# A change to a kernel

A Trainium2 kernel in raw Bass. Each change is traced through the code before it is run; then its result is given, and at the end why.

## The inputs

From the reference program:

~~~python
kernel_name = 'mk_decoder_postln_d4_seqx_r8_f991a1'
~~~

The reference program's inputs, by name, type and shape:

~~~text
x: float32 [4, 512, 128]
ctx_1024: float32 [4, 154, 128]
mask_BxSxS2_fk1: float32 [4, 512, 154]
L0_attn_Wq: float32 [128, 128]
L0_attn_bq: float32 [128]
L0_attn_Wk: float32 [128, 128]
L0_attn_bk: float32 [128]
L0_attn_Wv: float32 [128, 128]
L0_attn_bv: float32 [128]
L0_attn_dist_emb: float32 [255, 8]
L0_attn_Wo: float32 [128, 128]
L0_attn_bo: float32 [128]
L0_attn_ln_gamma: float32 [128]
L0_attn_ln_beta: float32 [128]
L0_xattn_w_q: float32 [16, 128, 64]
L0_xattn_w_k: float32 [16, 128, 64]
L0_xattn_w_v: float32 [16, 128, 64]
L0_xattn_w_o: float32 [16, 64, 128]
L0_ffn_w1: float32 [512, 128]
L0_ffn_conv_w: float32 [512, 1, 3]
L0_ffn_conv_b: float32 [512]
L0_ffn_w2: float32 [128, 512]
L1_attn_W_Q: float32 [512, 128]
L1_attn_W_K: float32 [512, 128]
L1_attn_W_V: float32 [512, 128]
L1_attn_W_g_w: float32 [512, 128]
L1_attn_W_g_b: float32 [512]
L1_attn_W_O: float32 [128, 512]
L1_attn_decay_log: float32 [8]
L1_xattn_Wq: float32 [128, 128]
L1_xattn_bq: float32 [128]
L1_xattn_Wk: float32 [128, 128]
L1_xattn_bk: float32 [128]
L1_xattn_Wv: float32 [128, 128]
L1_xattn_bv: float32 [128]
L1_ffn_router_w: float32 [8, 128]
L1_ffn_experts_bias: float32 [8]
L1_ffn_w1: float32 [8, 128, 256]
L1_ffn_w3: float32 [8, 128, 256]
L1_ffn_w2: float32 [8, 256, 128]
L1_ffn_sw1: float32 [1, 128, 256]
L1_ffn_sw3: float32 [1, 128, 256]
L1_ffn_sw2: float32 [1, 256, 128]
L2_attn_W_qkv: float32 [128, 384]
L2_attn_b_qkv: float32 [384]
L2_attn_W_out: float32 [128, 128]
L2_attn_b_out: float32 [128]
L2_xattn_Wq_c: float32 [128, 128]
L2_xattn_bq_c: float32 [128]
L2_xattn_Wk_s: float32 [128, 128]
L2_xattn_bk_s: float32 [128]
L2_xattn_Wv_s: float32 [128, 128]
L2_xattn_bv_s: float32 [128]
L2_xattn_Wq_s: float32 [128, 128]
L2_xattn_bq_s: float32 [128]
L2_xattn_Wk_c: float32 [128, 128]
L2_xattn_bk_c: float32 [128]
L2_xattn_Wv_c: float32 [128, 128]
L2_xattn_bv_c: float32 [128]
L2_xattn_Wg: float32 [128, 256]
L2_xattn_bg: float32 [128]
L2_ffn_Wg: float32 [128, 8]
L2_ffn_W1: float32 [8, 128, 256]
L2_ffn_W2: float32 [8, 256, 128]
L3_attn_Wqkv: float32 [128, 384]
L3_attn_Wo: float32 [128, 128]
L3_ffn_wg: float32 [32, 128]
L3_ffn_w1: float32 [32, 128, 128]
L3_ffn_w2: float32 [32, 128, 128]
L3_ffn_w3: float32 [32, 128, 128]
L3_ffn_sw1: float32 [128, 128]
L3_ffn_sw2: float32 [128, 128]
L3_ffn_sw3: float32 [128, 128]
~~~

## The kernel

This version passes the check below. Parts that the changes do not touch are left out, as marked.

~~~python
from contextlib import ExitStack, contextmanager
import concourse.bass as bass
from concourse import mybir
F32 = mybir.dt.float32
BF16 = mybir.dt.bfloat16
I32 = mybir.dt.int32
ALU = mybir.AluOpType
ACT = mybir.ActivationFunctionType
AX = mybir.AxisListType
P = 128
BATCH = 4
SEQ = 512
# ... lines 13 to 21 left out
    def __init__(self, eng, sem, done=0):
        self.eng, self.sem, self.done, self.n = eng, sem, done, 0
# ... lines 24 to 30 left out
    def sem(name):
        sems.append(nc.alloc_semaphore(name))
        return sems[-1]
# ... lines 34 to 36 left out
def add_and_norm(nc, k, name):
    with layer(nc) as sem, nc.Block() as block:
        added = sem(name + "_added")
        counted = sem(name + "_counted")
# ... lines 41 to 83 left out
        def _(act):
            for b in range(BATCH):
                act.wait_ge(x_turned, b + 1)
                nc.scalar.copy(k.xT[:, b * SEQ:(b + 1) * SEQ], k.ps[:, b, :])
# ... lines 88 to 96 left out
def experts(nc, k, name, n, weights, gated_unit, func, scratch):
    cols = 384 if gated_unit else 256
    with layer(nc) as sem, nc.Block() as block:
# ... lines 100 to 106 left out
        w = scratch[:, 0:2 * cols].rearrange("p (s c) -> p s c", s=2)
# ... lines 108 to 112 left out
        def _(sp):
            def load(e, s, again=True):
                if again:
                    sp.wait_ge(y_summed, 4 * e - 2)
                sp.dma_start(w[:, s:s + 1, :], weights[bass.ds(e, 1), :, :].rearrange("e p c -> p e c")).then_inc(slot_loaded[s], 16)
# ... lines 118 to 125 left out
        def _(pe):
            def up(u, c, s, first_wait):
# ... lines 128 to 130 left out
                xc = k.xT[:, c * SEQ:(c + 1) * SEQ]
# ... lines 132 to 135 left out
            def down(u, c, s):
                pe.wait_ge(hidden_ready, u + 3)
                pe.wait_ge(y_added, u + 1)
                for t in range(TPB):
                    mm = nc.tensor.matmul(k.ps[:, 4 + c % 2, t * P:(t + 1) * P], hidden[:, c % 2, t * P:(t + 1) * P], w[:, s, cols - P:cols], start=True, stop=True)
# ... lines 141 to 150 left out
                if i + 1 < 4 * rest:
                    s, c = divmod(i + 1, 4)
                    up(8 * pairs + i + 1, c, s, 16 * (pairs + 1))
                down(8 * pairs + i, i % 4, i // 4)
        @block.scalar
        def _(act):
            def chunk(u, c):
                act.wait_ge(up_ready, u + 1)
                if gated_unit:
                    act.wait_ge(hidden_ready, u + 1)
                    nc.scalar.activation(acted[:, c % 2, :], k.ps[:, c % 2, :], func).then_inc(act_ready, 1)
                else:
                    act.wait_ge(y_summed, u + 1)
                    nc.scalar.activation(hidden[:, c % 2, :], k.ps[:, c % 2, :], func).then_inc(hidden_ready, 1)
            act.sem_inc(hidden_ready, 2)
            with act.Fori(0, pairs) as j:
                for i in range(8):
                    chunk(8 * j + i, i % 4)
            for i in range(4 * rest):
                chunk(8 * pairs + i, i % 4)
        @block.vector
        def _(dve):
            def gate(u, c):
                if gated_unit:
                    dve.wait_ge(act_ready, u + 1)
                    dve.wait_ge(y_summed, u + 1)
                    nc.vector.tensor_tensor(hidden[:, c % 2, :], acted[:, c % 2, :], k.ps[:, 2 + c % 2, :], ALU.mult).then_inc(hidden_ready, 1)
            def add(u, e, c):
                dve.wait_ge(y_summed, u + 3)
                for t in range(TPB):
                    row = c * TPB + t
                    ins = nc.vector.scalar_tensor_tensor(out=k.y[:, row, :], in0=k.ps[:, 4 + c % 2, t * P:(t + 1) * P],
                                                         scalar=k.gates[:, row, bass.ds(e, 1)], in1=k.y[:, row, :],
                                                         op0=ALU.mult, op1=ALU.add)
                ins.then_inc(y_added, 1)
            dve.sem_inc(y_added, 2)
            nc.vector.memset(k.y[:], 0.0).then_inc(y_cleared, 1)
            gate(0, 0)
            with dve.Fori(0, pairs) as j:
                for i in range(8):
                    gate(8 * j + i + 1, (i + 1) % 4)
                    add(8 * j + i, 2 * j + i // 4, i % 4)
            for i in range(4 * rest):
                if i + 1 < 4 * rest:
                    gate(8 * pairs + i + 1, (i + 1) % 4)
                add(8 * pairs + i, 2 * pairs + i // 4, i % 4)
def l0_attn(nc, k):
    H, HD, HG, NI = 16, 8, 8, 16
    RB = SEQ // NI
    LB = P // NI
    NB = RB // 4
    NG = H // HG
    REL = SEQ - NI + P
    SCALE = HD ** -0.5
    at = [0]
    def take(n):
        at[0] += n
        return k.scratch[:, at[0] - n:at[0]]
    w = take(4 * DIM)
    qrep, krep = (take(H * P).rearrange("p (h c) -> p h c", h=H) for _ in range(2))
    repb = take(2 * H)
    cols = take(3)
    rows = take(3 * DIM).rearrange("p (n d) -> p n d", n=3)
    diag = take(NI)
    rel_q, rel_k = take(1024), take(1024)
    rel_t = take(REL)
    qT, kT = take(BATCH * SEQ), take(BATCH * SEQ)
    vT = take(2 * SEQ).rearrange("p (n l) -> p n l", n=2)
    v9 = take(TILES * H * 9).rearrange("p (t h d) -> p t h d", t=TILES, h=H)
    v_b = take(TPB * H * 9).rearrange("p (t h d) -> p t h d", t=TPB, h=H)
    kexp = take(H * SEQ).rearrange("p (g n h i) -> p g n h i", g=NG, n=RB, h=HG)
    qexp = take(HG * P).rearrange("p (n i h) -> p n i h", n=LB, h=HG)
    qhead = take(HG * P).rearrange("p (n i h) -> p n i h", n=LB, h=HG)
    a_rows = take(4 * SEQ).rearrange("p (n r) -> p n r", n=4)
    score = take(H * SEQ).rearrange("p (g h r) -> p g h r", g=NG, h=HG)
    probs = take(HG * SEQ).rearrange("p (h r) -> p h r", h=HG)
    probsT = take(2 * SEQ).rearrange("p (n r) -> p n r", n=2)
    top = take(H).rearrange("p (g h) -> p g h", g=NG)
    rinv = take(HG)
    assert at[0] <= SCRATCH, at[0]
# ... lines 231 to 236 stand in the diff
        proj_copied = sem("l0a_proj_copied")
        v_staged = sem("l0a_v_staged")
        v_turned = sem("l0a_v_turned")
        v_copied = sem("l0a_v_copied")
        kexp_ready = sem("l0a_kexp_ready")
        kexp_taken = sem("l0a_kexp_taken")
        qexp_ready = sem("l0a_qexp_ready")
        qexp_taken = sem("l0a_qexp_taken")
        qhead_ready = sem("l0a_qhead_ready")
        rel_ready = sem("l0a_rel_ready")
        a_ready = sem("l0a_a_ready")
        a_copied = sem("l0a_a_copied")
        a_moved = [sem(f"l0a_a_moved{n}") for n in range(4)]
        b_ready = sem("l0a_b_ready")
        b_added = sem("l0a_b_added")
        dve_step = sem("l0a_dve_step")
        max_ready = sem("l0a_max_ready")
        probs_ready = sem("l0a_probs_ready")
        probs_turned = sem("l0a_probs_turned")
        turned_copied = sem("l0a_turned_copied")
        heads_summed = sem("l0a_heads_summed")
        rinv_ready = sem("l0a_rinv_ready")
        o_ready = sem("l0a_o_ready")
        o_turned = sem("l0a_o_turned")
        oT_copied = sem("l0a_oT_copied")
        y_ready = sem("l0a_y_ready")
        UNITS = NG * TPB
        TURN_AT = (3, 4, 6, 7, 8, 10, 12, 13)
        LAST = BATCH * UNITS
# ... lines 266 to 272 stand in the diff
            with sp.Fori(0, BATCH * TPB) as tile:
                for hg in range(NG):
                    for n in range(LB):
                        sp.wait_ge(a_copied, tile * (NG * LB) + hg * LB + n + 8)
                        if n == 0:
                            sp.wait_ge(probs_ready, tile * (NG * LB) + hg * LB + n + 8)
                        sp.dma_start(score[n * NI:(n + 1) * NI, hg, :, :], a_rows[:, n % 4, :]).then_inc(a_moved[n % 4], 16)
        @block.tensor
        def _(pe):
            pe.sem_inc(b_ready, 1)
            pe.sem_inc(probs_turned, HG)
            pe.sem_inc(heads_summed, HG)
            pe.wait_ge(ones_set, 1)
            def spread_q(tile, hg, it, half):
                pe.wait_ge(qexp_taken, it * 2 + half + 1)
# ... lines 288 to 296 stand in the diff
                    pe.wait_ge(qexp_taken, it * 2 + 3)
                    pe.wait_ge(qhead_ready, it + 1)
                nc.tensor.matmul(k.ps[:, n % 2, :], qhead[:, n, :, :], kT[:, bass.ds(b * SEQ, SEQ)], start=True, stop=False)
                nc.tensor.matmul(k.ps[:, n % 2, :], qexp[:, n, :, :], rel_q[:, bass.ds(t * (-P) + (511 - n * NI), SEQ)], start=False, stop=True).then_inc(a_ready, 1)
            def last_term(tile, hg, base, g):
                pe.wait_ge(b_added, base + g + 1)
                if g == 0:
                    pe.wait_ge(rel_ready, tile + 1)
                for n in range(4):
                    r = 4 * g + n
                    mm = nc.tensor.matmul(k.ps[:, 2 + g % 2, n * P:(n + 1) * P], rel_t[:, (RB - 1 - r) * NI:(RB - 1 - r) * NI + P], kexp[:, hg, r, :, :], start=True, stop=True)
                mm.then_inc(b_ready, 1)
            def turn(base, h):
                pe.wait_ge(probs_ready, base + h + HG + 1)
                pe.wait_ge(turned_copied, base + h - 1)
                for r in range(TPB):
                    mm = nc.tensor.transpose(k.ps[:, 4 + h % 2, r * P:(r + 1) * P], probs[:, h, r * P:(r + 1) * P], k.ident[:])
                mm.then_inc(probs_turned, 1)
            def sum_head(hg, it, base, h):
                pe.wait_ge(turned_copied, base + h + 1)
                if h == 0:
                    pe.wait_ge(o_ready, it)
                for r in range(TPB):
                    mm = nc.tensor.matmul(k.ps[:, 6, h * 9:h * 9 + 9], probsT[:, h % 2, r * P:(r + 1) * P], v_b[:, r, hg * HG + h, :], start=(r == 0), stop=(r == TPB - 1))
                mm.then_inc(heads_summed, 1)
            def unit(b, t, hg, before=True, following=True, k_of=None, v_first=False):
                tile = b * TPB + t
                it = tile * NG + hg
                base = it * HG
                for s in range(16):
                    if s < 8:
                        rows_of(b, t, it, base, s)
                    else:
                        last_term(tile, hg, base, s - 8)
                    if following and s in (8, 9):
                        if k_of is not None and s == 8:
                            pe.wait_ge(kexp_taken, k_of[0] * H + (k_of[1] * HG + 7))
                        spread_q(tile + hg, 1 - hg, it + 1, s - 8)
                    if k_of is not None and s in SPREAD_K_AT:
                        if s == 11:
                            pe.wait_ge(qexp_taken, it * 2 + 5)
                        spread_k(*k_of, SPREAD_K_AT.index(s))
                    if before and s in TURN_AT:
                        turn(base, TURN_AT.index(s))
                    if before and s - 2 in TURN_AT:
                        if s == TURN_AT[0] + 2 and v_first:
                            pe.wait_ge(v_staged, b + 1)
                        sum_head(1 - hg, it, base, TURN_AT.index(s - 2))
# ... lines 345 to 351 stand in the diff
                        mm = nc.tensor.matmul(k.ps[:, b % 2 * 4 + n, :], w[:, n * DIM:(n + 1) * DIM], k.xT[:, b * SEQ:(b + 1) * SEQ], start=True, stop=True)
                    mm.then_inc(proj_ready, 1)
                if b:
                    pe.wait_ge(proj_copied, b)
                    for t in range(TPB):
# ... lines 357 to 367 stand in the diff
                unit(b, 0, 1, v_first=True)
                unit(b, 1, 0)
                with pe.Fori(1, TPB - 1) as t:
                    unit(b, t, 1)
                    unit(b, t + 1, 0)
                unit(b, TPB - 1, 1, k_of=(b + 1, 0))
                unit(b + 1, 0, 0, k_of=(b + 1, 1))
            b = BATCH - 1
            unit(b, 0, 1, v_first=True)
            unit(b, 1, 0)
            with pe.Fori(1, TPB - 1) as t:
                unit(b, t, 1)
                unit(b, t + 1, 0)
            unit(b, TPB - 1, 1, following=False)
            for h in range(HG):
                turn(LAST * HG, h)
                if h:
                    sum_head(1, LAST, LAST * HG, h - 1)
            sum_head(1, LAST, LAST * HG, HG - 1)
            pe.wait_ge(o_ready, LAST + 1)
            for b in range(BATCH):
                for t in range(TPB):
                    mm = nc.tensor.transpose(k.ps[:, b, t * P:(t + 1) * P], o[:, b * TPB + t, :], k.ident[:])
                mm.then_inc(o_turned, 1)
            for b in range(BATCH):
                pe.wait_ge(oT_copied, b + 1)
                for t in range(TPB):
                    mm = nc.tensor.matmul(k.ps[:, 4 + b, t * P:(t + 1) * P], oT[:, (b * TPB + t) * P:(b * TPB + t + 1) * P], w[:, 3 * DIM:4 * DIM], start=True, stop=True)
                mm.then_inc(y_ready, 1)
        @block.gpsimd
        def _(pool):
            nc.gpsimd.memset(v9[:, :, :, 8:9], 1.0).then_inc(ones_set, 1)
            def mask_q(at, hg):
                nc.gpsimd.tensor_tensor(qhead, qT[:, bass.ds(at, P)].rearrange("p (n i) -> p n i", i=NI).unsqueeze(3).to_broadcast([P, LB, NI, HG]),
                                        k.headmask[:, hg * HG:(hg + 1) * HG].unsqueeze(1).unsqueeze(1).to_broadcast([P, LB, NI, HG]), ALU.mult).then_inc(qhead_ready, 1)
            def window(t):
                nc.gpsimd.tensor_tensor(rel_t, rel_k[:, bass.ds(t * P + NI - 1, REL)], k.ones[:, 0:1].to_broadcast([P, REL]), ALU.mult).then_inc(rel_ready, 1)
            def stage_v(tile):
                nc.gpsimd.tensor_tensor(v_b.rearrange("p t h d -> p (t h d)"), v9[:, bass.ds(tile, TPB), :, :].rearrange("p t h d -> p (t h d)"), k.ones[:, 0:1].to_broadcast([P, TPB * H * 9]), ALU.mult).then_inc(v_staged, 1)
            def first_of_tile(tile):
                pool.wait_ge(a_ready, tile * (NG * LB) + LB)
                mask_q(tile * P, 1)
            def second_of_tile(tile, next_t):
                pool.wait_ge(a_ready, tile * (NG * LB) + 2 * LB)
                mask_q(tile * P + P, 0)
                pool.wait_ge(b_ready, tile * (NG * HG) + 2 * HG + 1)
                window(next_t)
            pool.wait_ge(proj_copied, BATCH)
            mask_q(0, 0)
            window(0)
            pool.wait_ge(v_copied, BATCH)
            stage_v(0)
            first_of_tile(0)
            with pool.Fori(0, BATCH - 1) as b:
                with pool.Fori(0, TPB - 1) as t:
                    second_of_tile(b * TPB + t, t + 1)
                    first_of_tile(b * TPB + t + 1)
                end = (b + 1) * TPB
                second_of_tile(end - 1, 0)
                first_of_tile(end)
                pool.wait_ge(heads_summed, end * (NG * HG) + HG)
                stage_v(end)
            with pool.Fori(0, TPB - 1) as t:
                second_of_tile(t + (BATCH - 1) * TPB, t + 1)
                first_of_tile(t + ((BATCH - 1) * TPB + 1))
        @block.scalar
# ... lines 434 to 440 stand in the diff
                    act.wait_ge(a_moved[n], b32)
                if n >= 4:
                    act.wait_ge(a_moved[n % 4], b32 + 16)
                nc.scalar.copy(a_rows[:, n % 4, :], k.ps[:, n % 2, :]).then_inc(a_copied, 1)
            def exp_head(hg, it, base, h):
                if h % 4 == 0:
                    act.wait_ge(max_ready, it * 2 + h // 4 - 1)
                act.wait_ge(probs_turned, base + h - HG + 1)
                nc.scalar.activation(probs[:, h, :], score[:, hg, h, :], ACT.Exp, bias=top[:, hg, h:h + 1], scale=SCALE).then_inc(probs_ready, 1)
            def unit(tile, hg, scores=True, before=True):
                it = tile * NG + hg
                base, b32 = it * HG, it * 32
                exps_first = (0, 0, 2, 5, 8, 8, 8, 8)
                h = 0
                for n in range(LB):
                    while before and h < exps_first[n]:
                        exp_head(1 - hg, it, base, h)
                        h += 1
                    if scores:
                        copy_rows(base, b32, n, before)
            for b in range(BATCH):
                act.wait_ge(proj_ready, b + 1)
                if b >= 2:
                    act.wait_ge(v_turned, b - 1)
                for n, t in enumerate((qT[:, b * SEQ:(b + 1) * SEQ], kT[:, b * SEQ:(b + 1) * SEQ], vT[:, b % 2, :])):
                    ins = nc.scalar.activation(t, k.ps[:, b % 2 * 4 + n, :], ACT.Identity, bias=cols[:, n:n + 1])
                ins.then_inc(proj_copied, 1)
                act.wait_ge(v_turned, b + 1)
                nc.scalar.copy(v9[:, b * TPB:(b + 1) * TPB, :, 0:8], k.ps[:, b % 2 * 4 + 3, :].rearrange("p (t h d) -> p t h d", t=TPB, h=H)).then_inc(v_copied, 1)
            unit(0, 0, before=False)
            with act.Fori(0, TILES - 1) as tile:
                unit(tile, 1)
                unit(tile + 1, 0)
            unit(TILES - 1, 1)
            unit(TILES, 0, scores=False)
            for b in range(BATCH):
                act.wait_ge(o_turned, b + 1)
                nc.scalar.copy(oT[:, b * SEQ:(b + 1) * SEQ], k.ps[:, b, :]).then_inc(oT_copied, 1)
        @block.vector
        def _(dve):
            dve.sem_inc(kexp_taken, 1)
            dve.sem_inc(qexp_taken, 1)
# ... lines 483 to 489 stand in the diff
                    ins = nc.vector.scalar_tensor_tensor(out=qexp[:, :, :, h], in0=k.ps[:, 7, (h % 4) * P:(h % 4 + 1) * P].rearrange("p (n i) -> p n i", i=NI),
                                                         scalar=repb[:, hg * HG + h:hg * HG + h + 1], in1=diag.unsqueeze(1).to_broadcast([P, LB, NI]), op0=ALU.add, op1=ALU.mult)
                ins.then_inc(qexp_taken, 1)
            def add_last(hg, it, base, g):
                dve.wait_ge(b_ready, base + g + 2)
                if g == 0:
                    for n in range(4):
                        dve.wait_ge(a_moved[n], it * 32 + 32)
                part = score[:, hg, :, g * 4 * NI:(g + 1) * 4 * NI].rearrange("p h (n j) -> p n h j", n=4)
                nc.vector.tensor_tensor(part, k.ps[:, 2 + g % 2, :].rearrange("p (n h j) -> p n h j", n=4, h=HG), part, ALU.add).then_inc(b_added, 1)
            def find_max(hg, it, base):
                dve.wait_ge(b_added, base + HG + 2)
                for half in range(2):
                    part = top[:, hg, half * 4:half * 4 + 4]
                    nc.vector.tensor_reduce(part, score[:, hg, half * 4:half * 4 + 4, :], AX.X, ALU.max, negate=True).then_inc(dve_step, 1)
                    dve.wait_ge(dve_step, it * 2 + half + 1)
                    nc.vector.tensor_scalar(part, part, SCALE, None, ALU.mult).then_inc(max_ready, 1)
            def copy_turned(base, h):
                dve.wait_ge(probs_turned, base + h + 1)
                dve.wait_ge(heads_summed, base + h - 1)
                nc.vector.tensor_copy(probsT[:, h % 2, :], k.ps[:, 4 + h % 2, :]).then_inc(turned_copied, 1)
            def divide(tile, hg, it, base):
                dve.wait_ge(heads_summed, base + HG)
                sums = k.ps[:, 6, 0:HG * 9].rearrange("p (h d) -> p h d", h=HG)
# ... lines 514 to 522 stand in the diff
                it = tile * NG + hg
                base = it * HG
                for s in range(16):
                    if following and s in (8, 9):
                        take_q(1 - hg, it + 1, s - 8)
                    if k_of is not None and s in SPREAD_K_AT:
                        take_k(*k_of, SPREAD_K_AT.index(s))
                    if s >= 9:
                        add_last(hg, it, base, s - 9)
                    if before and s in TURN_AT:
                        copy_turned(base, TURN_AT.index(s))
                add_last(hg, it, base, 7)
                find_max(hg, it, base)
                if before:
                    divide(tile - 1 + hg, 1 - hg, it, base)
# ... lines 538 to 544 stand in the diff
                    unit(b, t, 1)
                    unit(b, t + 1, 0)
                unit(b, TPB - 1, 1, k_of=(b + 1, 0))
                unit(b + 1, 0, 0, k_of=(b + 1, 1))
            b = BATCH - 1
            with dve.Fori(0, TPB - 1) as t:
                unit(b, t, 1)
                unit(b, t + 1, 0)
            unit(b, TPB - 1, 1, following=False)
            for h in range(HG):
                copy_turned(LAST * HG, h)
            divide(TILES - 1, 1, LAST, LAST * HG)
            for b in range(BATCH):
                dve.wait_ge(y_ready, b + 1)
                nc.vector.tensor_copy(k.y[:, b * TPB:(b + 1) * TPB, :], k.ps[:, 4 + b, :].rearrange("p (t d) -> p t d", t=TPB))
    with layer(nc) as sem, nc.Block() as block:
        dve_step = sem("l0n_dve_step")
        squared = sem("l0n_squared")
        centred = sem("l0n_centred")
        var_ready = sem("l0n_var_ready")
        rstd_ready = sem("l0n_rstd_ready")
        sq = k.scratch[:, SCRATCH - TILES * DIM:SCRATCH].rearrange("p (t d) -> p t d", t=TILES)
        stat, y3 = k.ln_stat, k.y
        def row(n):
            return rows[:, n:n + 1, :].to_broadcast([P, TILES, DIM])
        def col(n):
            return stat[:, n, :].unsqueeze(2).to_broadcast([P, TILES, DIM])
        @block.vector
        def _(dve):
            step = Chain(dve, dve_step)
            step(nc.vector.tensor_tensor(y3[:], y3[:], row(0), ALU.add))
            step(nc.vector.tensor_tensor(y3[:], y3[:], k.x[:], ALU.add))
            step(nc.vector.tensor_reduce(stat[:, 0, :], y3[:], AX.X, ALU.add))
            step(nc.vector.tensor_scalar(stat[:, 0, :], stat[:, 0, :], 1.0 / DIM, None, ALU.mult))
            nc.vector.tensor_tensor(y3[:], y3[:], col(0), ALU.subtract).then_inc(centred, 1)
            dve.wait_ge(squared, 1)
            step(nc.vector.tensor_reduce(stat[:, 1, :], sq, AX.X, ALU.add))
            nc.vector.tensor_scalar(stat[:, 1, :], stat[:, 1, :], 1.0 / DIM, 1e-12, ALU.mult, ALU.add).then_inc(var_ready, 1)
            dve.wait_ge(rstd_ready, 1)
            step(nc.vector.tensor_tensor(y3[:], y3[:], col(2), ALU.mult))
            step(nc.vector.tensor_tensor(y3[:], y3[:], row(1), ALU.mult))
            step(nc.vector.tensor_tensor(y3[:], y3[:], row(2), ALU.add))
        @block.scalar
        def _(act):
            act.wait_ge(centred, 1)
            nc.scalar.activation(sq, y3[:], ACT.Square).then_inc(squared, 1)
        @block.gpsimd
        def _(pool):
            pool.wait_ge(var_ready, 1)
            nc.gpsimd.tensor_tensor(stat[:, 2, :], stat[:, 1, :], k.minus_half[:], ALU.pow).then_inc(rstd_ready, 1)
def l0_xattn(nc, k):
    H, HD, U = 16, 64, 4
    UNITS = H // U
    PAIRS = H // 2
    NEG = 1e8
    at = [0]
    def take(n):
        at[0] += n
        return k.scratch[:, at[0] - n:at[0]]
    keys = take(H * BATCH * MEM).rearrange("p (h m) -> p h m", h=H)
    values = take(BATCH * 2 * H * DIM)[:MH].rearrange("p (c h d) -> p c h d", c=2 * BATCH, h=H)
    mask = take(TILES * MEM).rearrange("p (t m) -> p t m", t=TILES)
    left = at[0]
    wk = take(H * HD).rearrange("p (n d) -> p n d", n=PAIRS)
    wqT, wvT, wo = (take(PAIRS * DIM).rearrange("p (n d) -> p n d", n=PAIRS) for _ in range(3))
    kT = take(2 * BATCH * MEM).rearrange("p (n m) -> p n m", n=2)
    vwo = take(H * DIM)
    assert at[0] <= SCRATCH, at[0]
    with layer(nc) as sem, nc.Block() as block:
        w_loaded = sem("l0x_w_loaded")
        kT_ready = sem("l0x_kT_ready")
        kT_copied = sem("l0x_kT_copied")
        keys_ready = sem("l0x_keys_ready")
        keys_copied = sem("l0x_keys_copied")
        vwo_ready = sem("l0x_vwo_ready")
        vwo_copied = sem("l0x_vwo_copied")
        values_ready = sem("l0x_values_ready")
        values_copied = (sem("l0x_values_copied_even"), sem("l0x_values_copied_odd"))
        @block.sync
        def _(sp):
# ... lines 625 to 697 left out
    with layer(nc) as sem, nc.Block() as block:
# ... lines 699 to 718 left out
        def _(pe):
            pe.sem_inc(probs_turned, NB)
            pe.sem_inc(heads_summed, NB)
            def make_scores(b, it, base, t, u):
# ... lines 723 to 725 left out
                for h in range(U):
                    mm = nc.tensor.matmul(k.ps[:, 2 * (u % 2) + h // 2, (h % 2) * MEM:(h % 2 + 1) * MEM], xtile[:, t % 2, :], keys[:, U * u + h, bass.ds(b * MEM, MEM)], start=True, stop=True)
# ... lines 728 to 735 left out
            def sum_heads(b, it, base, t, g):
# ... lines 737 to 739 left out
                for c in range(2 * U):
                    mm = nc.tensor.matmul(y_bank(t), probsT[:, g, c, :], values[:, bass.ds(b * 2 + c % 2, 1), U * g + c // 2, :],
# ... lines 742 to 771 left out
        def _(act):
            act.sem_inc(turned_copied, NB)
            def stage_x(b, t):
                nc.scalar.copy(xtile[:, t % 2, :], k.xT[:, bass.ds(b * SEQ + t * P, P)]).then_inc(x_staged, 1)
# ... lines 776 to 785 left out
            def take_y(it, base, t):
                act.wait_ge(heads_summed, base + NB)
                nc.scalar.copy(k.y[:, bass.ds(it - 1, 1), :], y_bank(t).unsqueeze(1)).then_inc(y_taken, 1)
# ... lines 789 to 810 left out
        def _(dve):
# ... lines 812 to 814 left out
            def find_max(it, u):
# ... lines 816 to 819 left out
                nc.vector.tensor_tensor(m4, scores(u), mask[:, bass.ds(it, 1), :].unsqueeze(1).to_broadcast([P, 2, 2, MEM]), ALU.mult).then_inc(masked, 1)
                dve.wait_ge(masked, base + u + 3)
                nc.vector.tensor_tensor(m4, m4, negm[:, bass.ds(it, 1), :].unsqueeze(1).to_broadcast([P, 2, 2, MEM]), ALU.add).then_inc(lowered, 1)
# ... lines 823 to 837 left out
def l0_ffn(nc, k):
# ... lines 839 to 864 left out
        w_loaded = sem("l0f_w_loaded")
# ... lines 866 to 904 left out
    with layer(nc) as sem, nc.Block() as block:
# ... lines 906 to 963 left out
        def _(dve):
            dve.sem_inc(biased, 2)
            dve.sem_inc(y_taken, 2)
            with dve.Fori(0, BATCH) as b:
                step = Chain(dve, dve_step, b * (7 + 5 * TPB))
                xb = k.x[:, bass.ts(b, TPB), :]
# ... lines 970 to 977 left out
                for t in range(TPB + 2):
# ... lines 979 to 992 left out
                    if t >= 2:
                        g = t - 2
                        dve.wait_ge(y_summed, b * TPB + g + 1)
                        nc.vector.tensor_scalar(k.y[:, bass.ds(b * TPB + g, 1), :], k.ps[:, 5 + g % 2, 0:DIM].unsqueeze(1), hstat[:, g % 2, 0:1], wstat[:, 3:4], ALU.mult, ALU.mult).then_inc(y_taken, 1)
def l1_attn(nc, k):
    H, HD, W = 8, 64, 512
# ... lines 999 to 1021 left out
        w_loaded = sem("l1a_w_loaded")
# ... lines 1023 to 1048 left out
    with layer(nc) as sem, nc.Block() as block:
# ... lines 1050 to 1114 left out
        def _(act):
            act.sem_inc(y_taken, 1)
            with act.Fori(0, BATCH) as b:
                nc.scalar.copy(xb, k.xT[:, bass.ts(b, SEQ)]).then_inc(x_staged, 1)
# ... lines 1119 to 1130 left out
                nc.scalar.copy(k.y[:, bass.ts(b, TPB), :], k.ps[:, 6, :].rearrange("p (t d) -> p t d", t=TPB)).then_inc(y_taken, 1)
# ... lines 1132 to 1163 left out
def l1_xattn(nc, k):
    H, HD, U = 16, 8, 4
    UNITS = H // U
    NB = 4
    with layer(nc) as sem, nc.Block() as block:
        w_loaded = sem("l1x_w_loaded")
        proj_ready = sem("l1x_proj_ready")
        kv_ready = sem("l1x_kv_ready")
        ones_set = sem("l1x_ones_set")
# ... lines 1173 to 1211 left out
        def _(pe):
# ... lines 1213 to 1219 left out
            for n in range(BATCH):
                mm = nc.tensor.matmul(k.ps[:, 2 + n, :], wq, k.xT[:, n * SEQ:(n + 1) * SEQ], start=True, stop=True)
# ... lines 1222 to 1224 left out
            def make_scores(b, it, base, half, u):
# ... lines 1226 to 1230 left out
                for n in range(2):
                    mm = nc.tensor.matmul(k.ps[:, 2 * (u % 2) + n, 0:2 * MEM], qtile[:, half, :], kspread[:, bass.ds(b, 1), U * u + 2 * n:U * u + 2 * n + 2, :], start=True, stop=True)
# ... lines 1233 to 1240 left out
            def sum_heads(b, it, base, half, g):
# ... lines 1242 to 1244 left out
                for c in range(2 * U):
                    h = U * g + c // 2
                    mm = nc.tensor.matmul(k.ps[:, 6 + half, h * 9:h * 9 + 9], probsT[:, g, c, :], v9[:, bass.ds(b, 1), c % 2, h, :], start=(c % 2 == 0), stop=(c % 2 == 1))
# ... lines 1248 to 1277 left out
        def _(act):
# ... lines 1279 to 1285 left out
            def stage_q(at, half):
                nc.scalar.mul(qtile[:, half, :], qT[:, bass.ds(at, P)], HD ** -0.5).then_inc(q_staged, 1)
# ... lines 1288 to 1302 left out
        def _(dve):
# ... lines 1304 to 1320 left out
            def divide(it, base, half):
# ... lines 1322 to 1325 left out
                nc.vector.tensor_tensor(k.y[:, bass.ds(it - 1, 1), :].rearrange("p o (h d) -> p (o h) d", h=H), sums[:, :, 0:8], rinv.unsqueeze(2).to_broadcast([P, H, 8]), ALU.mult).then_inc(o_taken, 1)
# ... lines 1327 to 1342 left out
def l1_ffn(nc, k):
# ... lines 1344 to 1348 left out
    with layer(nc) as sem, nc.Block() as block:
# ... lines 1350 to 1364 left out
        def _(pe):
            pe.wait_ge(router_loaded, 32)
            for t in range(TILES):
                mm = nc.tensor.matmul(k.ps[:, 0, t * E:(t + 1) * E], k.xT[:, t * P:(t + 1) * P], router, start=True, stop=True)
# ... lines 1369 to 1395 left out
def l2_attn(nc, k):
    H, HD, WIN, N = 16, 8, 32, 16
# ... lines 1398 to 1418 left out
    with layer(nc) as sem, nc.Block() as block:
        w_loaded = sem("l2a_w_loaded")
# ... lines 1421 to 1492 left out
        def _(act):
            act.wait_ge(w_loaded, 112)
            act.sem_inc(y_done, 1)
            with act.Fori(0, BATCH) as b:
                act.wait_ge(y_done, b + 1)
                for half in range(2):
                    ins = nc.scalar.copy(xw[:, half:N:2, :], k.xT[:, bass.ds(b * SEQ + half * (WIN // 2), N // 2 * WIN)].rearrange("p (n w) -> p n w", w=WIN))
# ... lines 1500 to 1509 left out
        def _(dve):
            dve.wait_ge(w_loaded, 112)
            with dve.Fori(0, BATCH) as b:
# ... lines 1513 to 1529 left out
                step(nc.vector.tensor_tensor(k.y[:, bass.ts(b, TPB), :], k.ps[:, 5, :].rearrange("p (t d) -> p t d", t=TPB), outb.unsqueeze(1).to_broadcast([P, TPB, DIM]), ALU.add))
                dve.sem_inc(y_done, 1)
def l2_xattn(nc, k):
# ... lines 1533 to 1539 left out
    cols = take(4)
# ... lines 1541 to 1559 left out
    with layer(nc) as sem, nc.Block() as block:
        w_loaded = sem("l2x_w_loaded")
# ... lines 1562 to 1564 left out
        def _(sp):
            sp.dma_start(w.rearrange("p (n d) -> p n d", n=8), k.a["l2x_w"]).then_inc(w_loaded, 16)
            sp.dma_start(cols, k.a["l2x_cols"]).then_inc(w_loaded, 16)
# ... lines 1568 to 1579 left out
        def _(act):
            act.wait_ge(ctx_ready, 1)
            for i, (t, c) in enumerate(((ksT, 1), (qsT, 2))):
                nc.scalar.activation(t.rearrange("p (n m) -> p n m", n=2), k.ps[:, 2 * i:2 * i + 2, 0:2 * MEM], ACT.Identity, bias=cols[:, c:c + 1])
# ... lines 1584 to 1587 left out
    with layer(nc) as sem, nc.Block() as block:
# ... lines 1589 to 1613 left out
        def tiles(bank):
            return bank.rearrange("p (t d) -> p t d", t=TPB)
        @block.tensor
        def _(pe):
            with pe.Fori(0, BATCH) as b:
# ... lines 1619 to 1626 left out
                for t in range(TPB):
                    nc.tensor.matmul(k.ps[:, 3 + t // 2, (t % 2) * MEM:(t % 2 + 1) * MEM], qcT[:, t * P:(t + 1) * P], ksT[:, bass.ts(b, MEM)], start=True, stop=True)
# ... lines 1629 to 1642 left out
                for t in range(TPB):
                    for a in range(2):
                        nc.tensor.matmul(k.ps[:, 5, t * P:(t + 1) * P], p1T[:, a, t * P:(t + 1) * P], vs[:, bass.ds(b * 2 + a, 1), :], start=(a == 0), stop=(a == 1))
# ... lines 1646 to 1668 left out
        def _(act):
            act.sem_inc(y_done, 1)
            with act.Fori(0, BATCH) as b:
                act.wait_ge(y_done, b + 1)
                nc.scalar.copy(vsb, vs[:, bass.ts(b, 2), :])
                nc.scalar.copy(qsb.rearrange("p a m -> p (a m)"), qsT[:, bass.ts(b, MEM)])
                nc.scalar.copy(xb, k.xT[:, bass.ts(b, SEQ)]).then_inc(x_staged, 1)
                act.wait_ge(qk_ready, b + 1)
                nc.scalar.activation(qcT, k.ps[:, 0, :], ACT.Identity, bias=cols[:, 0:1])
                nc.scalar.activation(kcT, k.ps[:, 1, :], ACT.Identity, bias=cols[:, 3:4]).then_inc(qk_copied, 1)
# ... lines 1679 to 1695 left out
        def _(dve):
            with dve.Fori(0, BATCH) as b:
# ... lines 1698 to 1724 left out
                step(nc.vector.tensor_tensor(k.y[:, bass.ts(b, TPB), :], tiles(diff), tiles(s2i), ALU.add))
                dve.sem_inc(y_done, 1)
def l2_ffn(nc, k):
# ... lines 1728 to 1736 left out
    with layer(nc) as sem, nc.Block() as block:
# ... lines 1738 to 1743 left out
        counted = sem("l2f_counted")
# ... lines 1745 to 1758 left out
        def _(pe):
            pe.wait_ge(router_loaded, 16)
            for t in range(TILES):
                mm = nc.tensor.matmul(k.ps[:, 0, t * E:(t + 1) * E], k.xT[:, t * P:(t + 1) * P], router, start=True, stop=True)
# ... lines 1763 to 1829 left out
def l3_attn(nc, k):
    H, HD, NS = 16, 8, 4
# ... lines 1832 to 1853 left out
    with layer(nc) as sem, nc.Block() as block:
        w_loaded = sem("l3a_w_loaded")
        ones_set = sem("l3a_ones_set")
# ... lines 1857 to 1870 left out
        def _(pe):
            pe.wait_ge(w_loaded, 48)
            for b in range(BATCH):
                xb = k.xT[:, b * SEQ:(b + 1) * SEQ]
# ... lines 1875 to 1910 left out
    with layer(nc) as sem, nc.Block() as block:
# ... lines 1912 to 1982 left out
        def _(pool):
            def stage_q(at):
                nc.gpsimd.tensor_tensor(qtile[:, 0, :], qT[:, bass.ds(at, P)], k.ones[:], ALU.mult).then_inc(q_staged, 1)
# ... lines 1986 to 1988 left out
            def stage_k(at):
                nc.gpsimd.tensor_tensor(k_b, kT[:, bass.ds(at, SEQ)], k.ones[:, 0:1].to_broadcast([P, SEQ]), ALU.mult).then_inc(k_staged, 1)
            def spread(h):
                nc.gpsimd.tensor_tensor(kspread[:, h, :], k_b, k.headmask[:, h:h + 1].to_broadcast([P, SEQ]), ALU.mult).then_inc(k_spread, 1)
            def stage_v(at):
                nc.gpsimd.tensor_tensor(v_b.rearrange("p t h d -> p (t h d)"), v9[:, bass.ds(at, TPB), :, :].rearrange("p t h d -> p (t h d)"), k.ones[:, 0:1].to_broadcast([P, TPB * H * 9]), ALU.mult).then_inc(v_staged, 1)
# ... lines 1995 to 2053 left out
        def _(dve):
# ... lines 2055 to 2063 left out
            def divide(at, done, it, u, half):
# ... lines 2065 to 2068 left out
                nc.vector.tensor_tensor(o[:, bass.ds(at, 1), half * 64:(half + 1) * 64].rearrange("p o (h d) -> p (o h) d", h=HH), sums[:, :, 0:8], rinv[:, half, 0:HH].unsqueeze(2).to_broadcast([P, HH, 8]), ALU.mult).then_inc(o_taken, 1)
# ... lines 2070 to 2088 left out
def l3_xattn(nc, k):
    with layer(nc) as sem, nc.Block() as block:
# ... lines 2091 to 2098 left out
        def _(pe):
            for b in range(BATCH):
                if b:
                    pe.wait_ge(gated_ready, b)
                for a in range(2):
                    mm = nc.tensor.matmul(k.ps[:MH, a, :], k.ctxT[:, b * MEM + a * MH:b * MEM + (a + 1) * MH],
                                          k.xT[:, b * SEQ:(b + 1) * SEQ], start=True, stop=True)
# ... lines 2106 to 2130 left out
def l3_ffn(nc, k):
# ... lines 2132 to 2138 left out
    with layer(nc) as sem, nc.Block() as block:
# ... lines 2140 to 2145 left out
        counted = sem("l3f_counted")
# ... lines 2147 to 2155 left out
        def _(pe):
            pe.wait_ge(router_loaded, 16)
            for t in range(TILES):
                mm = nc.tensor.matmul(k.ps[:, 0, t * E:(t + 1) * E], k.xT[:, t * P:(t + 1) * P], router, start=True, stop=True)
# ... lines 2160 to 2211 left out
def decoder(nc, a, out, first=0, last=12):
    ctx = ExitStack()
    with ctx:
# ... lines 2215 to 2218 left out
        k.xT = ctx.enter_context(nc.sbuf_tensor("x_turned", [P, BATCH * SEQ], F32))
        k.ctx = ctx.enter_context(nc.sbuf_tensor("ctx_rows", [P, BATCH, 2, DIM], F32))
# ... lines 2221 to 2227 left out
        k.before = ctx.enter_context(nc.sbuf_tensor("before", [P, P], F32))
        k.desc = ctx.enter_context(nc.sbuf_tensor("desc", [P, 32], F32))
        k.gates = ctx.enter_context(nc.sbuf_tensor("gates", [P, TILES, 33], F32))
        k.scratch = ctx.enter_context(nc.sbuf_tensor("scratch", [P, SCRATCH], F32))
        k.ps = ctx.enter_context(nc.psum_tensor("banks", [P, 8, 512], F32))
# ... lines 2233 to 2255 left out
def prologue(nc, k, ctx):
    a = k.a
    with layer(nc) as sem, nc.Block() as block:
# ... lines 2259 to 2290 left out
        def _(dve):
            for b in range(BATCH):
                dve.wait_ge(turned, b + 1)
                nc.vector.tensor_copy(k.xT[:, b * SEQ:(b + 1) * SEQ], k.ps[:, b, :])
# ... lines 2295 to 2305 left out
def rest_laid_out(np, a):
# ... lines 2307 to 2347 left out
    a["l0a_w"] = np.concatenate([a["L0_attn_W" + n] for n in "qkvo"], 1)
    a["l0a_cols"] = np.stack([a["L0_attn_b" + n] for n in "qkv"], 1)
# ... lines 2350 to 2352 left out
    a["l0a_repb"] = np.concatenate([np.tile(a["L0_attn_b" + n].reshape(16, 8).T, (16, 1)) for n in "qk"], 1)
# ... lines 2354 to 2383 left out
~~~

## The check

Each version is built for the chip and then run in the instruction-level simulator with its race detector on. The run must end, and the outputs must be finite and agree with the reference within bounds. A version can fail by a data race, a semaphore race, a deadlock, NaN or inf, wrong values, a read of memory that it has not written, or a refusal by the build. The simulator fills memory that was never written with NaN and refuses most reads of bytes that still belong to an earlier tile. The race detector takes semaphore waits and drains, with what follows from them, as order. Queue order serves between TensorE's matmuls and transposes, except in the row-tile case below; on another engine it does not order a compute instruction's write after an earlier compute instruction's read, whatever the distance. It also counts as data races, when nothing orders them, two engines on one PSUM bank and 32-partition quadrant, reads included; two matmuls from different row tiles of one tiling mode into one bank and quadrant; and two Pool instructions in which different Q7 cores both read or both write the same 16 partitions, the cores being counted from each operand's start partition. A wait on an engine's compute instruction covers its earlier compute instructions. Most reads of SBUF or PSUM bytes last written under another tensor's name are refused, padding included.

## Change 1, to the kernel above

~~~diff
--- before.py
+++ after.py
@@ -231,6 +231,7 @@
     o = k.y
     oT = kexp.rearrange("p g n h i -> p (g n h i)")[:, 0:TILES * DIM]
     with layer(nc) as sem, nc.Block() as block:
+        proj_loaded = sem("l0a_proj_loaded")
         w_loaded = sem("l0a_w_loaded")
         ones_set = sem("l0a_ones_set")
         proj_ready = sem("l0a_proj_ready")
@@ -266,7 +267,9 @@
         SPREAD_K_AT = (2, 3, 4, 5, 6, 7, 11, 13)
         @block.sync
         def _(sp):
-            for t, src in ((w, "l0a_w"), (qrep, "l0a_qrep"), (krep, "l0a_krep"), (repb, "l0a_repb"), (cols, "l0a_cols"),
+            for t, src in ((w, "l0a_w"), (cols, "l0a_cols")):
+                sp.dma_start(t, k.a[src]).then_inc(proj_loaded, 16)
+            for t, src in ((qrep, "l0a_qrep"), (krep, "l0a_krep"), (repb, "l0a_repb"),
                            (diag, "l0a_diag"), (rel_q[:, 0:1023], "l0a_rel_q"), (rel_k[:, 0:1023], "l0a_rel_k")):
                 sp.dma_start(t, k.a[src]).then_inc(w_loaded, 16)
             sp.dma_start(rows, k.a["l0a_rows"].unsqueeze(0).to_broadcast([P, 3, DIM])).then_inc(w_loaded, 16)
@@ -288,9 +291,10 @@
                 for h in range(4):
                     mm = nc.tensor.matmul(k.ps[:, 7, h * P:(h + 1) * P], qrep[:, hg * HG + half * 4 + h, :], k.xT[:, bass.ds(tile * P, P)], start=True, stop=True)
                 mm.then_inc(qexp_ready, 1)
-            def spread_k(b, hg, n):
-                pe.wait_ge(kexp_taken, b * H + (hg * HG + n + 1))
-                nc.tensor.matmul(k.ps[:, 7, :], krep[:, hg * HG + n, :], k.xT[:, bass.ds(b * SEQ, SEQ)], start=True, stop=True).then_inc(kexp_ready, 1)
+            def spread_k(b, hg, n, bank=7):
+                if bank == 7:
+                    pe.wait_ge(kexp_taken, b * H + (hg * HG + n + 1))
+                nc.tensor.matmul(k.ps[:, bank, :], krep[:, hg * HG + n, :], k.xT[:, bass.ds(b * SEQ, SEQ)], start=True, stop=True).then_inc(kexp_ready, 1)
             def rows_of(b, t, it, base, n):
                 pe.wait_ge(a_copied, base + n + 6)
                 if n == 0:
@@ -345,7 +349,7 @@
                 if k_of is not None:
                     pe.wait_ge(kexp_taken, k_of[0] * H + (k_of[1] * HG + HG + 1))
             pe.wait_ge(ones_set, 1)
-            pe.wait_ge(w_loaded, 144)
+            pe.wait_ge(proj_loaded, 32)
             for b in range(BATCH + 1):
                 if b < BATCH:
                     for n in range(3):
@@ -357,11 +361,14 @@
                         mm = nc.tensor.transpose(k.ps[:, (b - 1) % 2 * 4 + 3, t * P:(t + 1) * P], vT[:, (b - 1) % 2, t * P:(t + 1) * P], k.ident[:])
                     mm.then_inc(v_turned, 1)
             pe.wait_ge(v_copied, BATCH)
+            pe.wait_ge(w_loaded, 112)
             for half in range(2):
                 spread_q(0, 0, 0, half)
             pe.wait_ge(qexp_taken, 3)
-            for h in range(HG):
-                spread_k(0, 0, h)
+            for n in range(HG):
+                if n >= 4:
+                    pe.wait_ge(kexp_taken, n - 2)
+                spread_k(0, 0, n, bank=n % 4)
             pe.wait_ge(kexp_taken, HG + 1)
             unit(0, 0, 0, before=False, k_of=(0, 1))
             with pe.Fori(0, BATCH - 1) as b:
@@ -434,7 +441,7 @@
         def _(act):
             act.sem_inc(a_copied, 7)
             act.sem_inc(probs_ready, 2 * HG)
-            act.wait_ge(w_loaded, 144)
+            act.wait_ge(proj_loaded, 32)
             def copy_rows(base, b32, n, before):
                 act.wait_ge(a_ready, base + n + 1)
                 if n < 4 and before:
@@ -483,7 +490,7 @@
             dve.sem_inc(b_added, 2)
             dve.sem_inc(turned_copied, HG)
             dve.sem_inc(o_ready, 1)
-            dve.wait_ge(w_loaded, 144)
+            dve.wait_ge(w_loaded, 112)
             def take_q(hg, it, half):
                 dve.wait_ge(qexp_ready, it * 2 + half + 1)
                 for h in range(4 * half, 4 * half + 4):
@@ -514,9 +521,9 @@
                 nc.vector.reciprocal(rinv.unsqueeze(2), sums[:, :, 8:9]).then_inc(rinv_ready, 1)
                 dve.wait_ge(rinv_ready, it)
                 nc.vector.tensor_tensor(o[:, bass.ds(tile, 1), hg * 64:(hg + 1) * 64].rearrange("p o (h d) -> p (o h) d", h=HG), sums[:, :, 0:8], rinv.unsqueeze(2).to_broadcast([P, HG, 8]), ALU.mult).then_inc(o_ready, 1)
-            def take_k(b, hg, n):
+            def take_k(b, hg, n, bank=7):
                 dve.wait_ge(kexp_ready, b * H + (hg * HG + n + 1))
-                nc.vector.scalar_tensor_tensor(out=kexp[:, hg, :, n, :], in0=k.ps[:, 7, :].rearrange("p (n i) -> p n i", i=NI),
+                nc.vector.scalar_tensor_tensor(out=kexp[:, hg, :, n, :], in0=k.ps[:, bank, :].rearrange("p (n i) -> p n i", i=NI),
                                                scalar=repb[:, H + hg * HG + n:H + hg * HG + n + 1], in1=diag.unsqueeze(1).to_broadcast([P, RB, NI]), op0=ALU.add, op1=ALU.mult).then_inc(kexp_taken, 1)
             def unit(b, t, hg, before=True, following=True, k_of=None):
                 tile = b * TPB + t
@@ -538,7 +545,7 @@
             for half in range(2):
                 take_q(0, 0, half)
             for n in range(HG):
-                take_k(0, 0, n)
+                take_k(0, 0, n, bank=n % 4)
             unit(0, 0, 0, before=False, k_of=(0, 1))
             with dve.Fori(0, BATCH - 1) as b:
                 with dve.Fori(0, TPB - 1) as t:
~~~

### Trace

1. The hunks, in order.
   - Hunk 1 adds semaphore `proj_loaded`.
   - Hunk 2 (SP) moves the loads of `w` and `cols` onto `proj_loaded`. The loads of `qrep`, `krep`, `repb`, `diag`, `rel_q`, `rel_k` and `rows` stay on `w_loaded`.
   - Hunk 3 (PE) gives `spread_k` a `bank` argument, and its `kexp_taken` wait runs only for bank 7.
   - Hunk 4 (PE) replaces the opening wait `w_loaded, 144` by `proj_loaded, 32`.
   - Hunk 5 (PE) adds `w_loaded, 112` after `v_copied`, and puts the first eight spreads in banks 0 to 3 with waits `kexp_taken, n - 2`.
   - Hunk 6 (ACT) replaces `w_loaded, 144` by `proj_loaded, 32`.
   - Hunk 7 (DVE) lowers `w_loaded` from 144 to 112.
   - Hunks 8 and 9 (DVE) give `take_k` the matching `bank`, `n % 4` in the first eight calls.

2. Load counts. Before, the loop list had `w, qrep, krep, repb, cols, diag, rel_q, rel_k`, eight loads, plus `rows`: 9 × 16 = 144. Now `w` and `cols` give 2 × 16 = 32 on `proj_loaded`. Six loads plus `rows` give 7 × 16 = 112 on `w_loaded`. Each wait asks for the full total of its semaphore, so no partial completion can satisfy it. The Trainium skill's page on DMA says only the full 16 per DMA means that all data landed, and both thresholds are that full sum.

3. PE reads before `w_loaded, 112`. In the projection loop the matmul reads `w[:, n * DIM:(n + 1) * DIM]` and `k.xT`, and the transposes read `vT` and `k.ident`. Only `w` comes from this layer's loads, and `proj_loaded, 32` covers it. `qrep` is first read in `spread_q(0, 0, 0, half)` and `krep` in `spread_k(0, 0, n, ...)`, both after the new `w_loaded, 112`. `rel_q` is read later still. PE is covered.

4. ACT reads. The projection activation reads `k.ps` and `cols[:, n:n + 1]`, and `cols` is on `proj_loaded`. The later `copy_rows`, `exp_head` and `oT` copies read PSUM, `score` and `top`. ACT itself reads nothing that is loaded on `w_loaded`.

5. DVE reads. `repb` and `diag` are used by `take_q` and `take_k`, after `dve.wait_ge(w_loaded, 112)`. `rows` is read in the next layer block by DVE, and its load is counted in the 112. DVE is covered.

6. Banks in the new spreads: is bank 0 to 3 free when `spread_k(0, 0, 0, bank=0)` writes? The projections for b = 0 and b = 2 use banks 0 to 2, and the transposes for those b use bank 3. ACT reads them, and its last increment is `v_copied` for b = 3. PE waits `v_copied, BATCH`, and a wait on an engine's compute instruction covers its earlier compute instructions. Banks 4 to 7 are likewise free, so `spread_q` in bank 7 is safe. The line `pe.wait_ge(v_copied, BATCH)` closes it.

7. Reuse of those banks. `dve.sem_inc(kexp_taken, 1)` starts the count at 1.
   - n = 0..3: banks 0, 1, 2, 3, with no wait needed.
   - n = 4: waits `kexp_taken` 2, so `take_k` n = 0 has finished reading bank 0.
   - n = 7: waits 5, so take 3 has finished with bank 3.
   - After the loop, `kexp_taken, HG + 1` = 9 means all eight are read, before `rows_of` writes banks 0 and 1.

   On the other side, `take_k(0, 0, n, bank=n % 4)` waits `kexp_ready, n + 1`, and PE matmuls complete in program order. While DVE reads bank 0, PE may write banks 1 to 3, which are other banks and no collision.

8. Can the new waits hang? DVE does `take_q` for halves 0 and 1 first. PE issues `spread_q` half 0 (needs `qexp_taken` 1, given initially) and half 1 (needs 2, after take 0), then `qexp_taken, 3`. The spreads and takes then alternate as in step 7. PE's `w_loaded, 112` depends only on DMAs that SP issues before its loop. No cycle appears.

9. Pool and the removed waits. Who else relied on `w_loaded, 144`? The removed waits stood on PE and ACT before the projections, so every later `proj_copied` increment implied that all nine loads had landed. Pool's whole printed body contains no `w_loaded` wait. It reads:
   - `pool.wait_ge(proj_copied, BATCH)`
   - `mask_q(0, 0)`, which reads `qT` and `k.headmask`
   - `window(0)`, which reads `rel_k[:, bass.ds(t * P + NI - 1, REL)]`.

   With t = 0, NI = 16 and REL = 512 − 16 + 128 = 624, this reads `rel_k` columns 15 to 638. The load writes `rel_k[:, 0:1023]`, so the ranges overlap.

10. Is there any remaining path from the `rel_k` DMA to `window(0)`? `proj_copied` reaches 4 from four ACT increments.
    - Each follows `proj_ready, b + 1`, from PE after `proj_loaded, 32`.
    - For b ≥ 2 each also follows `v_turned`, from PE after `proj_copied`.
    - PE's new `w_loaded, 112` stands after `v_copied, BATCH`, which is later than every `proj_copied` increment.
    - DVE's `w_loaded, 112` feeds `qexp_taken` and `kexp_taken`, none of which Pool waits on before `window(0)`.

    `proj_loaded` covers only the DMAs of `w` and `cols`. The skill's DMA page states that DMAs issued earlier on the same queue say nothing about later ones, and that completion is not in queue order. Here `rel_k` is in fact issued after both. No wait orders the `rel_k` write before the Pool read.

11. Later windows. `second_of_tile` calls `window(next_t)` after `a_ready` and `b_ready` waits. Those come from PE after its `w_loaded, 112`, so they are ordered. `window(0)` before `first_of_tile(0)` is the exposed read. `stage_v(0)` reads `v9`, ordered by `v_copied, BATCH`.

12. Weighing. Counts, banks and hand-offs of the spreads hold, and no hang was found. The one fault is that PE's and ACT's old wait on all loads also protected Pool's `window(0)` through `proj_copied`, and the split removes that. In time the `rel_k` load would most likely land during the projections, so values may well be right. If it does not land in time, unwritten or stale bytes would be read. The missing order exists on every schedule, whatever the timing, so the race detector should report the DMA write of `rel_k` against the Pool read. The forecast is a data race.

Verdict before the run: it fails with a data race (chance of passing: 4 in 100).

### Result

The version failed with a data race.

~~~text
RaceCondition: Single-core race (core 0)
READ(scratch) without proper synchronization with prior op WRITE(scratch) that updates l0a_w_loaded to 96, but this READ only waited on l0a_w_loaded >= 0 since its last clear or decrement (1 increments before that are not counted). The prior op is SDMA packets on HWDGE queue of SP (qSPDynamicHW) engines 0,1,2,3,4,5,6,7,8,9,10,11,12,13,14,15 (#10 on engine 0).
Prior Instruction I-145 :  SP DMACopy out=[dt.float32@scratch_set+6067:[[42000, 128], [1, 1023]]] in=[dt.float32@in_l0a_rel_k_set:[[1023, 128], [1, 1023]]] queue=qSPDynamicHW mode=Copy oob_is_err=True cce_op=AluOpType.bypass single_packet=False ant_dge_precooked=True  update:S[l0a_w_loaded]+=16
Current Instruction I-3130 :  PL TensorTensor out=[dt.float32@scratch_set+7091:[[42000, 128], [1, 624]]] in=[dt.float32@scratch_set+6082:[[42000, 128], [1, 624]], dt.float32@ones_set:[[128, 128], [0, 624]]] op=AluOpType.mult  update:S[l0a_rel_ready]++1
~~~

## Trying a fix

Steps 9 and 10 found this fault. The write is `rel_k` at 6067, the sixth load on `w_loaded` (96); the read at 6082, 15 columns on and 624 wide, is `window(0)`. Pool needs its own `w_loaded, 112` there, so that PE and ACT keep their earlier start.

~~~diff
--- before.py
+++ after.py
@@ -422,4 +422,5 @@
             pool.wait_ge(proj_copied, BATCH)
             mask_q(0, 0)
+            pool.wait_ge(w_loaded, 112)
             window(0)
             pool.wait_ge(v_copied, BATCH)
~~~

The wait asks for all seven loads, 7 × 16 = 112, so the `rel_k` write is ordered before `window(0)` and the later windows. The wait asks only for DMAs that SP issues before its loop, so it adds no cycle, and nothing in this block lowers or adds to the count afterwards. The risk left is a second race that the first report hid, in the spreads over banks 0 to 3, but steps 6 and 7 hold there. Chance of passing: 94 in 100.

The patched version passed the check.

The pass confirms that Pool's wait is enough for this check, and it bears out the changed banks and waits together; the patched version was not run on a chip. The patch cures the fault and keeps the whole change. It gives up that `window(0)` may start before all seven loads on `w_loaded` have landed, though of those loads it reads `rel_k` alone. The code shows no second place to mend.

## Why change 1 failed

Before the change, `wait_ge(w_loaded, 144)` at the head of PE and ACT stood before every `proj_copied` increment, so Pool's `pool.wait_ge(proj_copied, BATCH)` inherited the order after all nine loads.

The deciding rule is the check's: a read must be ordered after the write by waits or drains, or by what follows from them. The Trainium skill's DMA page adds that data has landed only once the full increment has arrived. A chip could be harmed too, since nothing makes the read wait.

The trace in hindsight. The forecast of the trace was right, and steps 9 and 10 decided it. The range "15 to 638" recounts correctly (15 + 624 − 1).

One statement is false. Step 10 says the DMA page states that "DMAs issued earlier on the same queue say nothing about later ones"; the page states the reverse direction, that the full count of a later DMA on one engine says nothing about the other 15 engines of an earlier DMA on 16. The finding does not need it.

Step 12's view that the load "would most likely land" in time is a guess that no run tested.

To carry over. When a wait for all loads is split or moved later on some engines, list every engine that had no wait of its own and was covered through their semaphores, and check its first read of each load left out of the early wait.
